# A change to a kernel

A Trainium2 kernel in raw Bass. Each change is traced through the code before it is run; then its result is given, and at the end why.

## The inputs

From the reference program:

~~~python
kernel_name = 'mk_gnn_resnorm_d4_gnn_r8_64c838'
~~~

The reference program's inputs, by name, type and shape:

~~~text
x: float32 [12500, 32]
src: int32 [200000]
dst: int32 [200000]
edge_attr_10: float32 [200000, 10]
edge_attr_3: float32 [200000, 3]
edge_weight: float32 [200000]
L1_gnn_W1: float32 [32, 48]
L1_gnn_b1: float32 [48]
L1_gnn_W2: float32 [48, 48]
L1_gnn_b2: float32 [48]
L1_gnn_Wl: float32 [48, 32]
L1_gnn_bl: float32 [32]
L2_gnn_W: float32 [32, 32]
L2_gnn_bias: float32 [32]
L3_gnn_W1: float32 [10, 16]
L3_gnn_W2: float32 [16, 896]
~~~

## The kernel

This version passes the check below.

~~~python
import numpy as np
import concourse.bass as bass
from concourse import mybir
F32 = mybir.dt.float32
BF16 = mybir.dt.bfloat16
I32 = mybir.dt.int32
ALU = mybir.AluOpType
ACT = mybir.ActivationFunctionType
AX = mybir.AxisListType
P = 128
N, E, D, H = 12500, 200000, 32, 48
NT = -(-N // P)
NP = NT * P
T = 1568
EP = T * P
C = 28
NIT = T // C // 2
C3 = 14
T3 = 2 * C3
NIT3 = T // T3
B3 = 7
NB = 14
NBLK = NT // NB
QE = 4 * P
RAD = 16
MUL, MOUT = 16, 8
WA, WB, WF = MUL * 24, MUL * 24, MUL * 8
SLOPE = (1.0 / 8.0 + 1.0 / 3.0) / 2.0
EPS = 1e-5
LAG = 2
TOKENS = 2
STOP = 4
PW_S, PW_V, INV_SQRT3, TANH_GAIN = 0.17677669529663687, 0.25, 0.5773502691896258, 1.593
RADIAL_SCALE = 2.0 ** 0.5 / 10.0 ** 0.5 / 16.0 ** 0.5
BIG = 3 * P + P + 4 + NT
class Chain:
    def __init__(self, eng, sem):
        self.eng, self.sem, self.base, self.k = eng, sem, 0, 0
    def inc(self, ins):
        ins.then_inc(self.sem, 1)
        self.k += 1
    def sync(self):
        self.eng.wait_ge(self.sem, self.base + self.k)
    def enter(self, i, per):
        self.start, self.per = self.k, per
        self.base, self.k = i * per + self.start, 0
    def leave(self, turns):
        assert self.k == self.per, (self.k, self.per)
        self.base, self.k = 0, self.start + turns * self.per
def bc(ap, axis, n):
    v = ap.unsqueeze(axis)
    shape = list(v.shape)
    shape[axis] = n
    return v.to_broadcast(shape)
def gnn(nc, x_in, src, dst, ea10, ea3, ew, W1, b1, W2, b2, Wl, bl, W3T, b3, R1, R2, cst, out, stop=4):
    from contextlib import ExitStack
    ctx = ExitStack()
    with ctx:
        def sb(name, shape, dt=F32):
            return ctx.enter_context(nc.sbuf_tensor(name, shape, dt))
        def ps(name, shape):
            return ctx.enter_context(nc.psum_tensor(name, shape, F32))
        def sem(name):
            return ctx.enter_context(nc.semaphore(name))
        def dram(name, shape, dt=F32):
            return nc.dram_tensor(name, shape, dt, kind="Internal").ap()
        tables = [x_in, dram("tab1", [NP, D]), dram("tab2", [NP, H]), dram("tab3", [NP, D]), dram("tab4", [NP, D])]
        width = [D, D, H, D, D]
        sums = [dram(f"sums{k}", [EP, width[k]]) for k in range(5)]
        radial_d = dram("radial", [P, T * P], BF16)
        cs = sb("cs", [P, BIG])
        ident, tri, before, iota = (cs[:, k * P:(k + 1) * P] for k in range(4))
        rows_of = [cs[:, 4 * P + k:4 * P + k + 1] for k in range(3)]
        edge0 = cs[:, 4 * P + 3:4 * P + 4]
        iota_b = sb("iota_b", [P, P], BF16)
        zero_b = sb("zero_b", [P, P], BF16)
        ones = sb("ones", [P, P])
        mask = sb("mask", [P, T])
        wgt = sb("wgt", [P, T])
        unit = sb("unit", [P, T * 3])
        big = sb("big", [P, 14080])
        grows = sb("grows", [P, 2 * C * H])
        idx = sb("idx", [P, 4 * C], I32)
        xs = sb("xs", [P, NT * D])
        own = sb("own", [P, NT * H])
        agg = sb("agg", [P, NT * H])
        carry = sb("carry", [P, H])
        fix = sb("fix", [P, H])
        same = sb("same", [P, P])
        firstd = sb("firstd", [P, 1])
        lastd = sb("lastd", [P, 1])
        ends = sb("ends", [P, NT], I32)
        end1 = sb("end1", [P, 1], I32)
        stat = sb("stat", [P, 8 * NT])
        posm = sb("posm", [P, NT])
        dinv = sb("dinv", [P, NT])
        blk1 = sb("blk1", [64, 96])
        blk2 = sb("blk2", [96, 96])
        blkl = sb("blkl", [96, 64])
        blk3 = sb("blk3", [64, 64])
        bias = sb("bias", [P, 2 * H + 2 * D])
        bias1, bias2 = bias[:, 0:H], bias[:, H:2 * H]
        biasl, bias3 = bias[:, 2 * H:2 * H + D], bias[:, 2 * H + D:]
        rw1 = sb("rw1", [10, P])
        rw1s = sb("rw1s", [10, RAD])
        wsp = sb("wsp", [P, 896], BF16)
        dstf = big[:, 0:T]
        dsti = big[:, T:2 * T].bitcast(I32)
        tmpi = big[:, 2 * T:3 * T].bitcast(I32)
        b_lo = big[:, 2 * T + T:3 * T + T // 2].bitcast(BF16)
        b_hi = big[:, 3 * T + T // 2:4 * T].bitcast(BF16)
        o = 4 * T
        onelo = [big[:, o + h * C * P // 2:o + (h + 1) * C * P // 2].bitcast(BF16) for h in range(2)]
        o += C * P
        onehi = [big[:, o + h * C * NT // 2:o + (h + 1) * C * NT // 2].bitcast(BF16) for h in range(2)]
        nrm = agg[:, 0:T]
        nrm2 = agg[:, T:2 * T]
        sq3 = own[:, 0:T * 3]
        w8 = big[:, 4 * T:4 * T + 896]
        wc = big[:, 4 * T + 896:4 * T + 1792]
        wb1 = big[:, 4 * T + 1792:4 * T + 2240].bitcast(BF16)
        wb2 = big[:, 4 * T + 2240:4 * T + 2688].bitcast(BF16)
        QC = C // 4
        emb = [big[0:10, h * QC * QE:(h + 1) * QC * QE] for h in range(2)]
        hres = [big[:, 2 * QC * QE + k * QE:2 * QC * QE + (k + 1) * QE] for k in range(2)]
        o = 2 * QC * QE + 2 * QE
        hspl = [big[:, o + h * QC * QE // 2:o + (h + 1) * QC * QE // 2].bitcast(BF16) for h in range(2)]
        o += QC * QE
        hmid = big[:, o:o + QE // 2].bitcast(BF16)
        stage_in = big[:, 0:NB * H]
        stage_T = big[:, 1024:1024 + 7 * P]
        work = big[:, 2048:2048 + NT * D]
        own48 = big[:, 5248:5248 + NT * H]
        rad = [big[:, h * C3 * P // 2:(h + 1) * C3 * P // 2].bitcast(BF16) for h in range(2)]
        o = C3 * P
        prod = [big[:, o + k * MUL * 72:o + (k + 1) * MUL * 72] for k in range(4)]
        o += 4 * MUL * 72
        xsc = [big[:, o + h * C3 * 64:o + h * C3 * 64 + C3 * 16] for h in range(2)]
        xve = [big[:, o + h * C3 * 64 + C3 * 16:o + (h + 1) * C3 * 64] for h in range(2)]
        o += 2 * C3 * 64
        pm = big[:, o:o + C3 * 48]
        o += C3 * 48
        pr = [big[:, o + h * C3 * 16:o + (h + 1) * C3 * 16] for h in range(2)]
        o += 2 * C3 * 16
        red = [agg[:, k * B3 * 72:(k + 1) * B3 * 72] for k in range(2)]
        sc = [own[:, k * B3 * 24:(k + 1) * B3 * 24] for k in range(2)]
        th = [own[:, (48 + k * 16) * B3:(64 + k * 16) * B3] for k in range(2)]
        vec = [own[:, (80 + k * 24) * B3:(104 + k * 24) * B3] for k in range(2)]
        msg = big[:, o:o + T3 * D]
        o += T3 * D
        assert o <= 14080, o
        bank = [ps(f"bank{k}", [P, 512]) for k in range(8)]
        hist = bank[0][:, 0:NT]
        s_cst, s_small, s_dst, s_ea, s_w8, s_x, s_bias = (sem(n) for n in (
            "s_cst", "s_small", "s_dst", "s_ea", "s_w8", "s_x", "s_bias"))
        s_v = sem("vector_chain")
        s_blk0, s_blk = sem("blocks_zeroed"), sem("blocks_loaded")
        s_sq, s_root = sem("square_ready"), sem("root_ready")
        s_setup = sem("setup_done")
        s_idx = [[sem(f"idx_in{k}{h}") for h in range(2)] for k in range(5)]
        s_g = [[sem(f"rows_in{k}{h}") for h in range(2)] for k in range(5)]
        s_scan = [sem(f"scanned{k}") for k in range(5)]
        s_st = [[sem(f"sums_out{k}{h}") for h in range(2)] for k in range(5)]
        s_tab = sem("table_out")
        s_fixmm, s_fixin, s_fixsum, s_fixout, s_node = (sem(n) for n in (
            "carry_summed", "fix_rows_in", "fix_added", "fix_rows_out", "node_rows_in"))
        s_ends = sem("ends_ready")
        s_one, s_hist, s_h0 = sem("onehot_ready"), sem("hist_done"), sem("hist_first")
        s_cum, s_cumd = sem("counts_ready"), sem("prefix_done")
        s_same, s_samed = sem("diag_ready"), sem("diag_done")
        s_stage, s_tp, s_tc, s_mm = sem("stage_in"), sem("transposed"), sem("transposed_copied"), sem("stage_mm")
        s_emb = [sem("emb_in0"), sem("emb_in1")]
        s_hmm, s_hact, s_hdone, s_hout = sem("h_mm"), sem("h_act"), sem("h_split"), [sem("h_out0"), sem("h_out1")]
        s_tabrdy = sem("table_ready")
        s_out = sem("out")
        s_rad = [sem("rad_in0"), sem("rad_in1")]
        s_wmm, s_mul, s_red, s_redc, s_sc, s_th = sem("w_mm"), sem("products"), sem("reduced"), sem("reduced_copied"), sem("scalars"), sem("tanh_ready")
        s_xc = sem("x_compact")
        s_gate = {e: sem(f"gate_{e}") for e in ("pool", "sp", "act", "pe", "dve")}
        def gate(eng, who, s, v):
            eng.wait_ge(s, v)
            eng.sem_inc(s_gate[who], 1)
        stores = 0
        block = ctx.enter_context(nc.Block())
        def rows(ap, k):
            return ap.rearrange("p (t f) -> p t f", f=k)
        sums_v = [s.rearrange("(p t) f -> p (t f)", p=P) for s in sums]
        npass = min(5, stop + 1) if stop > 1 else stop
        passes = list(range({1: 1, 2: 3, 3: 4, 4: 5}[stop]))
        @block.sync
        def _(sp):
            sp.dma_start(cs[:, :], cst).then_inc(s_cst, 16)
            sp.dma_start(dsti, dst).then_inc(s_dst, 16)
            sp.dma_start(wgt[:, :], ew).then_inc(s_ea, 16)
            sp.dma_start(unit[:, :], ea3).then_inc(s_ea, 16)
            for g in range(8):
                sp.dma_start(w8[g * RAD:(g + 1) * RAD, :], R2).then_inc(s_w8, 16)
            sp.dma_start(rw1s[:, :], R1).then_inc(s_small, 16)
            sp.dma_start(rows(xs[:, :], D), x_in.rearrange("(j p) f -> p j f", p=P)).then_inc(s_x, 16)
            for b, s in ((b1, bias1), (b2, bias2), (bl, biasl), (b3, bias3)):
                sp.dma_start(s, b.to_broadcast([P, b.shape[1]])).then_inc(s_bias, 16)
            sp.wait_ge(s_blk0, 1)
            for m, W, fi, fo in ((blk1, W1, D, H), (blk2, W2, H, H), (blkl, Wl, H, D), (blk3, W3T, D, D)):
                for q in range(2):
                    sp.dma_start(m[q * fi:(q + 1) * fi, q * fo:(q + 1) * fo], W).then_inc(s_blk, 16)
            def pass_traffic(k, f):
                src_v = src
                half = C * f
                for h in range(2):
                    sp.dma_start(idx[:, h * C:(h + 1) * C], src_v[:, h * C:(h + 1) * C]).then_inc(s_idx[k][h], 16)
                def turn(i, last):
                    for h in range(2):
                        gate(sp, "sp", s_scan[k], 2 * i + h + 1)
                        sp.dma_start(sums_v[k][:, bass.ds((2 * i + h) * half, half)],
                                     grows[:, h * half:(h + 1) * half]).then_inc(s_st[k][h], 16)
                        if not last:
                            sp.dma_start(idx[:, h * C:(h + 1) * C],
                                         src_v[:, bass.ds((2 * i + 2 + h) * C, C)]).then_inc(s_idx[k][h], 16)
                        if k == 1:
                            gate(sp, "sp", s_hdone, QC * (2 * i + h + 1))
                            sp.dma_start(radial_d[:, bass.ds((2 * i + h) * (C * P), C * P)], hspl[h]).then_inc(s_hout[h], 16)
                            if not last:
                                sp.dma_start(emb[h], ea10[:, bass.ds((2 * i + 2 + h) * (C * P), C * P)]).then_inc(s_emb[h], 16)
                if k == 1:
                    for h in range(2):
                        sp.dma_start(emb[h], ea10[:, h * C * P:(h + 1) * C * P]).then_inc(s_emb[h], 16)
                with sp.Fori(0, NIT - 1) as i:
                    turn(i, False)
                turn(NIT - 1, True)
            def table_out(k, n):
                sp.wait_ge(s_tabrdy, n)
                f = width[k]
                a = xs if k == 4 else own
                sp.dma_start(tables[k].rearrange("(j p) f -> p j f", p=P), rows(a[:, 0:NT * f], f)).then_inc(s_tab, 16)
            n = 0
            for k in passes:
                if k == 4:
                    def load_idx(i, h):
                        for q, ind in enumerate((src, dst)):
                            sp.dma_start(idx[:, (2 * h + q) * C3:(2 * h + q + 1) * C3],
                                         ind[:, bass.ds(i * T3 + h * C3, C3)]).then_inc(s_idx[4][h], 16)
                    def load_rad(i, h):
                        sp.dma_start(rad[h], radial_d[:, bass.ds(i * (T3 * P) + h * C3 * P, C3 * P)]).then_inc(s_rad[h], 16)
                    def store(i):
                        gate(sp, "sp", s_scan[4], i + 1)
                        sp.dma_start(sums_v[4][:, bass.ds(i * (T3 * D), T3 * D)], msg).then_inc(s_st[4][0], 16)
                    def turn(i, prev, more, more2):
                        if prev:
                            store(i - 1)
                        if more:
                            gate(sp, "sp", s_xc, 2 * i + 2 + TOKENS)
                            load_idx(i + 1, 1)
                            gate(sp, "sp", s_mul, i * T3 + C3)
                            load_rad(i + 1, 0)
                        if more2:
                            gate(sp, "sp", s_xc, 2 * i + 3 + TOKENS)
                            load_idx(i + 2, 0)
                        if more:
                            gate(sp, "sp", s_mul, i * T3 + T3)
                            load_rad(i + 1, 1)
                    for h in range(2):
                        load_idx(0, h)
                        load_rad(0, h)
                    gate(sp, "sp", s_xc, 1 + TOKENS)
                    load_idx(1, 0)
                    turn(0, False, True, True)
                    with sp.Fori(1, NIT3 - 2) as i:
                        turn(i, True, True, True)
                    turn(NIT3 - 2, True, True, False)
                    turn(NIT3 - 1, True, False, False)
                    store(NIT3 - 1)
                else:
                    pass_traffic(k, width[k])
                if k + 1 in passes:
                    table_out(k + 1, k + 1)
            sp.wait_ge(s_tabrdy, len(passes))
            sp.dma_start(out.rearrange("(j p) f -> p j f", p=P), rows(xs[:, :], D)).then_inc(s_out, 16)
            sp.wait_ge(s_out, 16)
        @block.gpsimd
        def _(pool):
            for k in passes:
                f = width[k]
                if k:
                    pool.wait_ge(s_tab, 16 * k)
                if k < 4:
                    def turn(i, first):
                        for h in range(2):
                            gate(pool, "pool", s_idx[k][h], 16 * i + 16)
                            if not first:
                                gate(pool, "pool", s_st[k][h], 16 * i)
                            for j in range(C):
                                pool.indirect_dma_start(
                                    grows[:, (h * C + j) * f:(h * C + j + 1) * f], None, tables[k],
                                    bass.IndirectOffsetOnAxis(idx[:, h * C + j:h * C + j + 1], 0)).then_inc(s_g[k][h], 16)
                    turn(0, True)
                    with pool.Fori(1, NIT) as i:
                        turn(i, False)
                    turns = NIT
                else:
                    with pool.Fori(0, NIT3) as i:
                        for h in range(2):
                            gate(pool, "pool", s_idx[4][h], 32 * i + 32)
                            gate(pool, "pool", s_xc, 2 * i + h - 1 + TOKENS)
                            for j in range(C3):
                                for q in range(2):
                                    at = ((h * C3 + j) * 2 + q)
                                    pool.indirect_dma_start(
                                        grows[:, at * D:(at + 1) * D], None, tables[4],
                                        bass.IndirectOffsetOnAxis(idx[:, (2 * h + q) * C3 + j:(2 * h + q) * C3 + j + 1], 0)
                                    ).then_inc(s_g[4][h], 16)
                    turns = NIT3
                for h in range(1 if k == 4 else 2):
                    pool.wait_ge(s_st[k][h], 16 * turns)
                if k == 0:
                    pool.wait_ge(s_ends, 1)
                pool.indirect_dma_start(fix[:, 0:f], None, sums[k], bass.IndirectOffsetOnAxis(end1[:, 0:1], 0)).then_inc(s_fixin, 16)
                pool.wait_ge(s_fixsum, k + 1)
                pool.indirect_dma_start(sums[k], bass.IndirectOffsetOnAxis(end1[:, 0:1], 0), fix[:, 0:f], None).then_inc(s_fixout, 16)
                pool.wait_ge(s_fixout, 16 * (k + 1))
                if k == 0:
                    pool.wait_ge(s_ends, 2)
                for j in range(NT):
                    pool.indirect_dma_start(agg[:, j * f:(j + 1) * f], None, sums[k],
                                            bass.IndirectOffsetOnAxis(ends[:, j:j + 1], 0)).then_inc(s_node, 16)
        @block.scalar
        def _(act):
            act.wait_ge(s_sq, 1)
            act.activation(nrm, nrm, ACT.Sqrt).then_inc(s_root, 1)
            roots = 1
            for k in passes:
                if k == 0:
                    act.wait_ge(s_sq, roots + 1)
                    act.activation(stat[:, NT:2 * NT], stat[:, 0:NT], ACT.Sqrt).then_inc(s_root, 1)
                    roots += 1
                if k == 1:
                    def turn(i, first):
                        for h in range(2):
                            if not first:
                                gate(act, "act", s_hout[h], 16 * i)
                            for q in range(QC):
                                n = (2 * i + h) * QC + q
                                gate(act, "act", s_hmm, n + 1)
                                pb = bank[2 + (h * QC + q) % 2][:, :]
                                act.activation(hspl[h][:, q * QE:(q + 1) * QE], pb, ACT.Relu, scale=RADIAL_SCALE).then_inc(s_hact, 1)
                                if not (first and h == 0 and q < 2):
                                    gate(act, "act", s_hdone, n - 1)
                                act.activation(hres[(h * QC + q) % 2], pb, ACT.Relu, scale=RADIAL_SCALE).then_inc(s_hact, 1)
                    turn(0, True)
                    with act.Fori(1, NIT) as i:
                        turn(i, False)
                if k == 4:
                    act.sem_inc(s_xc, TOKENS)
                    act.sem_inc(s_redc, TOKENS)
                    def compact(i, h, wait):
                        gate(act, "act", s_g[4][h], 16 * 2 * C3 * (i + 1))
                        if wait:
                            gate(act, "act", s_mul, i * T3 + h * C3 - C3)
                        g = rows(grows[:, h * C3 * 64:(h + 1) * C3 * 64], D)
                        act.copy(rows(xsc[h], 8), g[:, :, 0:8])
                        act.copy(rows(xve[h], 24), g[:, :, 8:32]).then_inc(s_xc, 1)
                    def batch(i, b):
                        n = 4 * i + b
                        gate(act, "act", s_red, B3 * n + B3)
                        if not (isinstance(i, int) and n < 2):
                            gate(act, "act", s_sc, 2 * n - 2)
                        act.copy(red[b % 2], bank[4 + b % 2][:, 0:B3 * 72]).then_inc(s_redc, 1)
                        gate(act, "act", s_sc, 2 * n + 1)
                        act.activation(rows(th[b % 2], 16), rows(sc[b % 2], 24)[:, :, 0:16], ACT.Tanh).then_inc(s_th, 1)
                    def turn(i, first, last):
                        if not first:
                            batch(i - 1, 3)
                        compact(i, 1, not first)
                        batch(i, 0)
                        batch(i, 1)
                        if not last:
                            compact(i + 1, 0, True)
                        batch(i, 2)
                    compact(0, 0, False)
                    turn(0, True, False)
                    with act.Fori(1, NIT3 - 1) as i:
                        turn(i, False, False)
                    turn(NIT3 - 1, False, True)
                    batch(NIT3 - 1, 3)
                for st in {0: [], 1: [0], 2: [1, 2], 3: [3], 4: []}[k]:
                    fi = (D, H, H, D)[st]
                    with act.Fori(0, NBLK) as b:
                        gate(act, "act", s_tp, st * NBLK + b + 1)
                        act.copy(stage_T[0:2 * fi, 0:4 * P], bank[0][0:2 * fi, :])
                        act.copy(stage_T[0:2 * fi, 4 * P:7 * P], bank[1][0:2 * fi, 0:3 * P]).then_inc(s_tc, 1)
                if k != 1:
                    act.wait_ge(s_sq, roots + 1)
                    act.activation(stat[:, NT:2 * NT], stat[:, 0:NT], ACT.Sqrt).then_inc(s_root, 1)
                    roots += 1
        @block.vector
        def _(v):
            ch = Chain(v, s_v)
            TT, TS = v.tensor_tensor, v.tensor_scalar
            def step(ins):
                ch.inc(ins)
                ch.sync()
            for m in (blk1, blk2, blkl, blk3):
                last = v.memset(m[:, :], 0.0)
            ch.inc(last)
            ch.sync()
            v.sem_inc(s_blk0, 1)
            v.wait_ge(s_cst, 16)
            v.wait_ge(s_dst, 16)
            step(v.tensor_copy(dstf, dsti))
            v.tensor_copy(iota_b[:, :], iota)
            v.memset(mask[:, 0:1], 0.0)
            v.tensor_copy(firstd[:, :], dstf[:, 0:1])
            v.tensor_copy(lastd[:, :], dstf[:, T - 1:T])
            TT(mask[:, 1:T], dstf[:, 1:T], dstf[:, 0:T - 1], ALU.is_equal)
            step(v.tensor_single_scalar(tmpi, dsti, 7, ALU.logical_shift_right))
            step(v.tensor_copy(b_hi, tmpi))
            step(v.tensor_single_scalar(tmpi, dsti, 127, ALU.bitwise_and))
            step(v.tensor_copy(b_lo, tmpi))
            step(TS(agg[:, 0:T], dstf, firstd[:, 0:1], None, ALU.is_equal))
            step(v.tensor_reduce(stat[:, 0:1], agg[:, 0:T], axis=AX.X, op=ALU.add))
            step(TS(stat[:, 1:2], stat[:, 0:1], edge0, -1.0, ALU.add, ALU.add))
            v.tensor_copy(end1[:, :], stat[:, 1:2])
            step(TS(same[:, :], ident, firstd[:, 0:1], None, ALU.mult))
            v.memset(ones[:, :], 1.0).then_inc(s_same, 1)
            v.wait_ge(s_samed, 1)
            step(TS(same[:, :], bank[1][:, 0:P], lastd[:, 0:1], None, ALU.is_equal))
            TT(same[:, :], same[:, :], before, ALU.mult).then_inc(s_ends, 1)
            v.wait_ge(s_ea, 32)
            step(TT(sq3, unit[:, :], unit[:, :], ALU.mult))
            v.tensor_reduce(nrm2, rows(sq3, 3), axis=AX.X, op=ALU.add)
            v.tensor_reduce(nrm, rows(sq3, 3), axis=AX.X, op=ALU.add).then_inc(s_sq, 1)
            def refine(y, d, t):
                step(v.reciprocal(y, y))
                step(TT(t, y, y, ALU.mult))
                step(TT(t, t, d, ALU.mult))
                step(TS(t, t, -0.5, 1.5, ALU.mult, ALU.add))
                step(TT(y, y, t, ALU.mult))
            v.wait_ge(s_w8, 128)
            wv = w8.rearrange("p (k u w) -> p k u w", k=7, u=MUL)
            ab = wc[:, 0:WA].rearrange("p (u c) -> p u c", c=24)
            pb_ = wc[:, WA:WA + WB].rearrange("p (u c) -> p u c", c=24)
            fv = wc[:, WA + WB:896].rearrange("p (u c) -> p u c", c=8)
            for blk, dest, at, scale in ((0, ab, 0, PW_S), (2, ab, 8, PW_S), (4, ab, 16, PW_V),
                                         (1, pb_, 0, PW_S), (3, pb_, 8, PW_S), (6, pb_, 16, PW_V * 1.5 ** 0.5)):
                TS(dest[:, :, at:at + 8], wv[:, blk, :, :], scale, None, ALU.mult)
            step(TS(fv, wv[:, 6, :, :], -PW_V * 1.5 ** 0.5 / 3.0, None, ALU.mult))
            step(v.scalar_tensor_tensor(out=fv, in0=wv[:, 5, :, :], scalar=PW_V * INV_SQRT3, in1=fv, op0=ALU.mult, op1=ALU.add))
            step(v.tensor_copy(wb1, wc))
            step(TT(wc, wc, wb1, ALU.subtract))
            step(v.tensor_copy(wb2, wc))
            step(TT(wc, wc, wb2, ALU.subtract))
            step(TS(wsp[:, :], wc, rows_of[2], None, ALU.mult))
            step(v.scalar_tensor_tensor(out=wsp[:, :], in0=wb2, scalar=rows_of[1], in1=wsp[:, :], op0=ALU.mult, op1=ALU.add))
            step(v.scalar_tensor_tensor(out=wsp[:, :], in0=wb1, scalar=rows_of[0], in1=wsp[:, :], op0=ALU.mult, op1=ALU.add))
            v.wait_ge(s_small, 16)
            step(v.tensor_copy(rw1[:, :].rearrange("k (g r) -> k g r", g=8), bc(rw1s[:, :], 1, 8)))
            v.wait_ge(s_root, 1)
            refine(nrm, nrm2, own[:, 0:T])
            step(TT(rows(unit[:, :], 3), rows(unit[:, :], 3), bc(nrm, 2, 3), ALU.mult))
            v.memset(zero_b[:, :], 0.0).then_inc(s_h0, 1)
            roots = 1
            def scans(k, f, rowsbuf, i, h, cols):
                m = mask[:, bass.ds((2 * i + h) * cols, cols)]
                for c in range(f):
                    last = v.tensor_tensor_scan(out=rowsbuf[:, :, c], data0=m, data1=rowsbuf[:, :, c],
                                                initial=carry[:, c:c + 1], op0=ALU.mult, op1=ALU.add)
                step(last)
                step(v.tensor_copy(carry[:, 0:f], rowsbuf[:, cols - 1, :]))
                v.sem_inc(s_scan[k], 1)
            def newton_norm(x):
                nonlocal roots
                x3, w3 = rows(x, D), rows(work, D)
                s0, s1, s2, s3 = (stat[:, q * NT:(q + 1) * NT] for q in range(4))
                step(v.tensor_reduce(s2, x3, axis=AX.X, op=ALU.add))
                step(TS(s2, s2, 1.0 / D, None, ALU.mult))
                step(TT(x3, x3, bc(s2, 2, D), ALU.subtract))
                step(TT(work, x, x, ALU.mult))
                step(v.tensor_reduce(s2, w3, axis=AX.X, op=ALU.add))
                TS(s0, s2, 1.0 / D, EPS, ALU.mult, ALU.add).then_inc(s_sq, 1)
                roots += 1
                v.wait_ge(s_root, roots)
                refine(s1, s0, s3)
                step(TT(x3, x3, bc(s1, 2, D), ALU.mult))
            for k in passes:
                f = width[k]
                step(v.memset(carry[:, :], 0.0))
                if k < 4:
                    half = C * f
                    def body(i, h):
                        g = rows(grows[:, h * half:(h + 1) * half], f)
                        v.wait_ge(s_g[k][h], 16 * C * (i + 1))
                        if k == 0:
                            step(TT(g, g, bc(wgt[:, bass.ds((2 * i + h) * C, C)], 2, f), ALU.mult))
                        else:
                            v.sem_inc(s_gate["dve"], 1)
                        scans(k, f, g, i, h, C)
                        if k == 0:
                            gate(v, "dve", s_hist, 2 * i + 1)
                            lo = b_lo[:, bass.ds((2 * i + h) * C, C)]
                            hi = b_hi[:, bass.ds((2 * i + h) * C, C)]
                            TT(onelo[h].rearrange("p (t c) -> p t c", c=P), bc(lo, 2, P), bc(iota_b[:, :], 1, C), ALU.is_equal)
                            TT(onehi[h].rearrange("p (t c) -> p t c", c=NT), bc(hi, 2, NT), bc(iota_b[:, 0:NT], 1, C), ALU.is_equal).then_inc(s_one, 1)
                        if k == 1:
                            for q in range(QC):
                                n = (2 * i + h) * QC + q
                                hs = hspl[h][:, q * QE:(q + 1) * QE]
                                hr = hres[(h * QC + q) % 2]
                                v.wait_ge(s_hact, 2 * n + 2)
                                step(TT(hr, hr, hs, ALU.subtract))
                                step(v.tensor_copy(hmid, hr))
                                v.tensor_copy(hs[32:64, :], hmid[32:64, :])
                                TT(hs[96:128, :], hr[96:128, :], hmid[96:128, :], ALU.subtract).then_inc(s_hdone, 1)
                    per = {0: 6, 1: 2 * (2 + 2 * QC), 2: 4, 3: 4}[k]
                    with v.Fori(0, NIT) as i:
                        ch.enter(i, per)
                        for h in range(2):
                            body(i, h)
                    ch.leave(NIT)
                else:
                    def project(i, h):
                        v.wait_ge(s_xc, 2 * i + h + 1 + TOKENS)
                        v.sem_inc(s_gate["dve"], 1)
                        xv4 = xve[h].rearrange("p (t u i) -> p t u i", u=MUL, i=3)
                        pm4 = pm.rearrange("p (t u i) -> p t u i", u=MUL, i=3)
                        nv = rows(unit[:, bass.ds(i * (T3 * 3) + h * C3 * 3, C3 * 3)], 3)
                        step(TT(pm4, xv4, bc(nv, 2, MUL), ALU.mult))
                        step(v.tensor_reduce(rows(pr[h], MUL), pm4, axis=AX.X, op=ALU.add))
                    def products(i, t):
                        h, th_ = t // C3, t % C3
                        q = t % 2
                        pk = prod[t % 4].rearrange("p (u c) -> p u c", c=72)
                        v.wait_ge(s_wmm, i * T3 + t + 1)
                        TT(pk[:, :, 0:24], bank[q][:, 0:WA].rearrange("p (u c) -> p u c", c=24),
                           bc(xsc[h][:, th_ * MUL:(th_ + 1) * MUL], 2, 24), ALU.mult)
                        TT(pk[:, :, 24:48], bank[2 + q][:, 0:WB].rearrange("p (u c) -> p u c", c=24),
                           bc(pr[h][:, th_ * MUL:(th_ + 1) * MUL], 2, 24), ALU.mult)
                        TT(pk[:, :, 48:72].rearrange("p u (i w) -> p u i w", i=3),
                           bc(bank[2 + q][:, WB:512].rearrange("p (u w) -> p u w", w=8), 2, 3),
                           bc(xve[h][:, th_ * 48:(th_ + 1) * 48].rearrange("p (u i) -> p u i", i=3), 3, 8),
                           ALU.mult).then_inc(s_mul, 1)
                    def scalars(i, b):
                        r = rows(red[b % 2], 72)
                        v.wait_ge(s_redc, 4 * i + b + 1 + TOKENS)
                        TT(rows(sc[b % 2], 24), r[:, :, 0:24], r[:, :, 24:48], ALU.add).then_inc(s_sc, 1)
                    def messages(i, b, wait):
                        n = 4 * i + b
                        r, s_, t_, e_ = (rows(a[b % 2], w) for a, w in ((red, 72), (sc, 24), (th, 16), (vec, 24)))
                        cols = bass.ds(i * T3 + b * B3, B3)
                        mg = rows(msg, D)[:, b * B3:(b + 1) * B3, :]
                        mv = mg[:, :, 8:32].rearrange("p t (w i) -> p t i w", i=3)
                        if wait:
                            gate(v, "dve", s_st[4][0], 16 * i)
                        v.wait_ge(s_th, n + 1)
                        v.scalar_tensor_tensor(out=mg[:, :, 0:8], in0=t_[:, :, 0:8], scalar=TANH_GAIN, in1=bc(wgt[:, cols], 2, 8),
                                               op0=ALU.mult, op1=ALU.mult)
                        ch.inc(v.scalar_tensor_tensor(out=t_[:, :, 8:16], in0=t_[:, :, 8:16], scalar=TANH_GAIN,
                                                      in1=bc(wgt[:, cols], 2, 8), op0=ALU.mult, op1=ALU.mult))
                        e4 = e_.rearrange("p t (i w) -> p t i w", i=3)
                        nb = rows(unit[:, bass.ds(i * (T3 * 3) + b * B3 * 3, B3 * 3)], 3)
                        step(TT(e4, bc(s_[:, :, 16:24], 2, 3), bc(nb, 3, 8), ALU.mult))
                        step(TT(e_, e_, r[:, :, 48:72], ALU.add))
                        TT(mv, e4, bc(t_[:, :, 8:16], 2, 3), ALU.mult).then_inc(s_sc, 1)
                    def scan_part(i, part):
                        m = mask[:, bass.ds(i * T3, T3)]
                        mr = rows(msg, D)
                        if part == 0:
                            v.wait_ge(s_sc, 8 * i + 8)
                            v.sem_inc(s_gate["dve"], 1)
                        for c in range(part * 8, part * 8 + 8):
                            last = v.tensor_tensor_scan(out=mr[:, :, c], data0=m, data1=mr[:, :, c],
                                                        initial=carry[:, c:c + 1], op0=ALU.mult, op1=ALU.add)
                        if part == 3:
                            step(last)
                            step(v.tensor_copy(carry[:, 0:D], mr[:, T3 - 1, :]))
                            v.sem_inc(s_scan[4], 1)
                    def turn(i, first, last):
                        for t in range(T3):
                            products(i, t)
                            if not first and t == LAG:
                                scalars(i - 1, 3)
                            if not first and t == LAG + 1:
                                messages(i - 1, 3, False)
                            if not first and LAG + 1 <= t < LAG + 5:
                                scan_part(i - 1, t - LAG - 1)
                            for b in range(3):
                                if t == (b + 1) * B3 + LAG:
                                    scalars(i, b)
                                if t == (b + 1) * B3 + LAG + 1:
                                    messages(i, b, b == 0 and not first)
                            if t == C3 - 2:
                                project(i, 1)
                            if t == T3 - 1 and not last:
                                project(i + 1, 0)
                    project(0, 0)
                    turn(0, True, False)
                    per, start = 4 * 3 + 2 + 4, ch.k
                    with v.Fori(1, NIT3 - 1) as i:
                        ch.per, ch.start = per, start
                        ch.base, ch.k = (i - 1) * per + start, 0
                        turn(i, False, False)
                    ch.leave(NIT3 - 2)
                    turn(NIT3 - 1, False, True)
                    scalars(NIT3 - 1, 3)
                    messages(NIT3 - 1, 3, False)
                    for part in range(4):
                        scan_part(NIT3 - 1, part)
                if k == 0:
                    v.wait_ge(s_hist, 2 * NIT + 2)
                    cnt = stat[:, 2 * NT:3 * NT]
                    step(v.tensor_copy(cnt, hist))
                    v.sem_inc(s_cum, 1)
                    step(TS(posm[:, :], cnt, 1.0, None, ALU.min))
                    TS(stat[:, 0:NT], cnt, 1.0, None, ALU.add).then_inc(s_sq, 1)
                    v.wait_ge(s_cumd, 1)
                    step(v.tensor_copy(stat[:, 3 * NT:4 * NT], bank[1][:, NT:2 * NT]))
                    step(v.memset(stat[:, 5 * NT:6 * NT], 1.0))
                    step(v.tensor_tensor_scan(out=stat[:, 4 * NT:5 * NT], data0=stat[:, 5 * NT:6 * NT], data1=stat[:, 3 * NT:4 * NT],
                                              initial=0.0, op0=ALU.mult, op1=ALU.add))
                    step(TT(stat[:, 4 * NT:5 * NT], stat[:, 4 * NT:5 * NT], stat[:, 3 * NT:4 * NT], ALU.subtract))
                    step(TT(stat[:, 4 * NT:5 * NT], stat[:, 4 * NT:5 * NT], bank[1][:, 0:NT], ALU.add))
                    step(TS(stat[:, 4 * NT:5 * NT], stat[:, 4 * NT:5 * NT], -1.0, 0.0, ALU.add, ALU.max))
                    v.tensor_copy(ends[:, :], stat[:, 4 * NT:5 * NT]).then_inc(s_ends, 1)
                    roots += 1
                    v.wait_ge(s_root, roots)
                    step(v.tensor_copy(dinv[:, :], stat[:, NT:2 * NT]))
                    refine(dinv[:, :], stat[:, 0:NT], stat[:, 5 * NT:6 * NT])
                v.wait_ge(s_fixin, 16 * (k + 1))
                v.wait_ge(s_fixmm, k + 1)
                TT(fix[:, 0:f], fix[:, 0:f], bank[7][:, 0:f], ALU.add).then_inc(s_fixsum, 1)
                v.wait_ge(s_node, 16 * NT * (k + 1))
                if k == 0:
                    v.wait_ge(s_x, 16)
                    v.wait_ge(s_bias, 64)
                a3 = rows(agg[:, 0:NT * f], f)
                o3 = rows(own[:, 0:NT * f], f)
                step(TT(a3, a3, bc(posm[:, :], 2, f), ALU.mult))
                if k == 0:
                    step(v.scalar_tensor_tensor(out=xs[:, :], in0=xs[:, :], scalar=2.0, in1=agg[:, 0:NT * D], op0=ALU.mult, op1=ALU.add))
                    newton_norm(xs[:, :])
                    step(TT(o3, rows(xs[:, :], D), bc(dinv[:, :], 2, D), ALU.mult))
                elif k < 4:
                    for st in {1: [0], 2: [1, 2], 3: [3]}[k]:
                        fi, fo = ((D, H), (H, H), (H, D), (D, D))[st]
                        per = {0: 6, 1: 5, 2: 3, 3: 6}[st]
                        with v.Fori(0, NBLK) as b:
                            ch.enter(b, per)
                            n = st * NBLK + b
                            si = rows(stage_in[:, 0:NB * fi], fi)
                            a = rows(agg[:, bass.ds(b * (NB * fi), NB * fi)], fi)
                            o_ = rows(own[:, bass.ds(b * (NB * fi), NB * fi)], fi)
                            dv = dinv[:, bass.ds(b * NB, NB)]
                            if st == 2:
                                ch.inc(v.tensor_copy(si, a))
                            else:
                                step(TT(si, a, o_, ALU.add))
                                ch.inc(TT(si, si, bc(dv, 2, fi), ALU.mult))
                            ch.sync()
                            v.sem_inc(s_stage, 1)
                            v.wait_ge(s_mm, n + 1)
                            v.sem_inc(s_gate["dve"], 1)
                            for part, (bk, c0, cn) in enumerate(((2, 0, 8), (3, 8, 6))):
                                pv = rows(bank[bk][:, 0:cn * fo], fo)
                                if st == 0 or st == 1:
                                    bb = bias1 if st == 0 else bias2
                                    w_ = rows(work[:, c0 * fo:(c0 + cn) * fo], fo)
                                    last = TT(w_, pv, bc(bb, 1, cn), ALU.add)
                                else:
                                    bb = biasl if st == 2 else bias3
                                    w_ = rows(work[:, c0 * fo:(c0 + cn) * fo], fo)
                                    last = TT(w_, pv, bc(bb, 1, cn), ALU.add)
                            step(last)
                            wk = work[:, 0:NB * fo]
                            if st in (0, 1):
                                dst_t = own48 if st == 0 else agg
                                dd = dst_t[:, bass.ds(b * (NB * fo), NB * fo)]
                                if st == 0:
                                    step(v.scalar_tensor_tensor(out=wk, in0=wk, scalar=SLOPE, in1=wk, op0=ALU.mult, op1=ALU.max))
                                    step(TT(rows(dd, fo), rows(wk, fo), bc(dv, 2, fo), ALU.mult))
                                    step(v.memset(stat[:, 7 * NT:7 * NT + 1], 0.0))
                                else:
                                    step(v.scalar_tensor_tensor(out=dd, in0=wk, scalar=SLOPE, in1=wk, op0=ALU.mult, op1=ALU.max))
                                    step(v.memset(stat[:, 7 * NT:7 * NT + 1], 0.0))
                            else:
                                xx = xs[:, bass.ds(b * (NB * fo), NB * fo)]
                                if st == 3:
                                    step(TS(wk, wk, 0.0, None, ALU.max))
                                    step(v.memset(stat[:, 7 * NT:7 * NT + 1], 0.0))
                                step(TT(xx, xx, wk, ALU.add))
                        ch.leave(NBLK)
                    if k == 1:
                        step(v.tensor_copy(own[:, :], own48))
                    if k >= 2:
                        newton_norm(xs[:, :])
                    if k == 2:
                        step(TT(rows(own[:, 0:NT * D], D), rows(xs[:, :], D), bc(dinv[:, :], 2, D), ALU.mult))
                else:
                    step(TT(xs[:, :], xs[:, :], agg[:, 0:NT * D], ALU.add))
                    newton_norm(xs[:, :])
                v.sem_inc(s_tabrdy, 1)
        @block.tensor
        def _(pe):
            pe.wait_ge(s_same, 1)
            pe.wait_ge(s_cst, 16)
            pe.matmul(bank[1][:, 0:P], ones[:, :], same[:, :], start=True, stop=True).then_inc(s_samed, 1)
            for k in passes:
                f = width[k]
                if k == 0:
                    pe.wait_ge(s_h0, 1)
                    pe.matmul(hist, zero_b[:, :], zero_b[:, 0:NT], start=True, stop=False).then_inc(s_hist, 1)
                    with pe.Fori(0, NIT) as i:
                        for h in range(2):
                            gate(pe, "pe", s_one, 2 * i + h + 1)
                            for j in range(C):
                                last = pe.matmul(hist, onelo[h][:, j * P:(j + 1) * P], onehi[h][:, j * NT:(j + 1) * NT],
                                                 start=False, stop=False)
                            last.then_inc(s_hist, 1)
                    pe.matmul(hist, zero_b[:, :], zero_b[:, 0:NT], start=False, stop=True).then_inc(s_hist, 1)
                    pe.wait_ge(s_cum, 1)
                    cnt = stat[:, 2 * NT:3 * NT]
                    pe.matmul(bank[1][:, 0:NT], tri, cnt, start=True, stop=True)
                    pe.matmul(bank[1][:, NT:2 * NT], ones[:, :], cnt, start=True, stop=True).then_inc(s_cumd, 1)
                if k == 1:
                    def turn(i, first):
                        for h in range(2):
                            gate(pe, "pe", s_emb[h], 16 * i + 16)
                            for q in range(QC):
                                n = (2 * i + h) * QC + q
                                if not (first and h == 0 and q < 2):
                                    gate(pe, "pe", s_hact, 2 * (n - 1))
                                pe.matmul(bank[2 + (h * QC + q) % 2][:, :], rw1[:, :], emb[h][:, q * QE:(q + 1) * QE],
                                          start=True, stop=True).then_inc(s_hmm, 1)
                    turn(0, True)
                    with pe.Fori(1, NIT) as i:
                        turn(i, False)
                if k == 4:
                    def weights(i, t):
                        h = t // C3
                        if t % C3 == 0:
                            gate(pe, "pe", s_rad[h], 16 * i + 16)
                        lt = rad[h][:, (t % C3) * P:(t % C3 + 1) * P]
                        pe.matmul(bank[t % 2][:, 0:WA], lt, wsp[:, 0:WA], start=True, stop=True)
                        pe.matmul(bank[2 + t % 2][:, :], lt, wsp[:, WA:896], start=True, stop=True).then_inc(s_wmm, 1)
                    def reduce(i, t):
                        b, j = t // B3, t % B3
                        if j == 0:
                            gate(pe, "pe", s_redc, 4 * i + b - 1 + TOKENS)
                        for u in range(MUL):
                            last = pe.matmul(bank[4 + b % 2][:, j * 72:(j + 1) * 72], ident, prod[t % 4][:, u * 72:(u + 1) * 72],
                                             start=(u == 0), stop=(u == MUL - 1))
                        last.then_inc(s_red, 1)
                    def turn(i, last):
                        for t in range(T3):
                            gate(pe, "pe", s_mul, i * T3 + t + 1)
                            if t + 2 < T3:
                                weights(i, t + 2)
                            elif not last:
                                weights(i + 1, t + 2 - T3)
                            reduce(i, t)
                    weights(0, 0)
                    weights(0, 1)
                    with pe.Fori(0, NIT3 - 1) as i:
                        turn(i, False)
                    turn(NIT3 - 1, True)
                pe.wait_ge(s_scan[k], NIT3 if k == 4 else 2 * NIT)
                pe.matmul(bank[7][:, 0:f], same[:, :], carry[:, 0:f], start=True, stop=True).then_inc(s_fixmm, 1)
                for st in {0: [], 1: [0], 2: [1, 2], 3: [3], 4: []}[k]:
                    fi, fo = ((D, H), (H, H), (H, D), (D, D))[st]
                    wb = (blk1, blk2, blkl, blk3)[st]
                    if st == 0:
                        pe.wait_ge(s_blk, 128)
                    with pe.Fori(0, NBLK) as b:
                        gate(pe, "pe", s_stage, st * NBLK + b + 1)
                        for q in range(7):
                            last = pe.transpose(bank[q // 4][0:2 * fi, (q % 4) * P:(q % 4 + 1) * P],
                                                stage_in[:, q * 2 * fi:(q + 1) * 2 * fi], ident)
                        last.then_inc(s_tp, 1)
                        gate(pe, "pe", s_tc, st * NBLK + b + 1)
                        for q in range(7):
                            last = pe.matmul(bank[2 + q // 4][:, (q % 4) * 2 * fo:(q % 4 + 1) * 2 * fo],
                                             stage_T[0:2 * fi, q * P:(q + 1) * P], wb[:, :], start=True, stop=True)
                        last.then_inc(s_mm, 1)
def kernel(x, src, dst, edge_attr_10, edge_attr_3, edge_weight, L1_gnn_W1, L1_gnn_b1, L1_gnn_W2, L1_gnn_b2,
           L1_gnn_Wl, L1_gnn_bl, L2_gnn_W, L2_gnn_bias, L3_gnn_W1, L3_gnn_W2):
    import numpy as _np
    import concourse.bacc as _bacc
    from concourse.bass_utils import run_bass_kernel_spmd as _run
    def edges(a, fill):
        a = _np.asarray(a)
        a = _np.concatenate([a, _np.full((EP - E,) + a.shape[1:], fill, a.dtype)])
        return a.reshape((P, T) + a.shape[1:])
    cst = _np.zeros((P, BIG), _np.float32)
    cst[:, 0:P] = _np.eye(P)
    cst[:, P:2 * P] = _np.triu(_np.ones((P, P)))
    cst[:, 2 * P:3 * P] = _np.triu(_np.ones((P, P)), 1)
    cst[:, 3 * P:4 * P] = _np.arange(P)
    parts = [0] * 16 + [1] * 16 + [0] * 16 + [1] * 16 + [2] * 16 + [-1] * 16 + [0] * 16 + [-1] * 16
    for k in range(3):
        cst[:, 4 * P + k] = _np.array([q == k for q in parts])
    cst[:, 4 * P + 3] = _np.arange(P) * T
    x = _np.asarray(x)
    arrays = {
        "x": _np.concatenate([x, _np.zeros((NP - N, D), x.dtype)]),
        "src": edges(src, 0), "dst": edges(dst, N),
        "ea10": _np.ascontiguousarray(edges(edge_attr_10, 0).transpose(2, 1, 0).reshape(10, T * P)),
        "ea3": edges(edge_attr_3, 1).reshape(P, T * 3), "ew": edges(edge_weight, 0),
        "W1": L1_gnn_W1, "b1": _np.asarray(L1_gnn_b1).reshape(1, H), "W2": L1_gnn_W2, "b2": _np.asarray(L1_gnn_b2).reshape(1, H),
        "Wl": L1_gnn_Wl, "bl": _np.asarray(L1_gnn_bl).reshape(1, D), "W3T": _np.ascontiguousarray(_np.asarray(L2_gnn_W).T),
        "b3": _np.asarray(L2_gnn_bias).reshape(1, D), "R1": L3_gnn_W1, "R2": L3_gnn_W2, "cst": cst,
    }
    arrays = {f"in_{n}": _np.ascontiguousarray(a) for n, a in arrays.items()}
    nc = _bacc.Bacc("TRN2", target_bir_lowering=False, num_devices=1)
    args = [nc.dram_tensor(n, a.shape, mybir.dt.from_np(a.dtype), kind="ExternalInput").ap() for n, a in arrays.items()]
    args.append(nc.dram_tensor("out_x", (NP, D), F32, kind="ExternalOutput").ap())
    gnn(nc, *args, stop=STOP)
    r = _run(nc, [arrays], core_ids=[0])
    return r.results[0]["out_x"][0:N]
~~~

## The check

Each version is built for the chip and then run in the instruction-level simulator with its race detector on. The run must end, and the outputs must be finite and agree with the reference within bounds. A version can fail by a data race, a semaphore race, a deadlock, NaN or inf, wrong values, a read of memory that it has not written, or a refusal by the build. The simulator fills memory that was never written with NaN and refuses most reads of bytes that still belong to an earlier tile.

## Change 1, to the kernel above

~~~diff
--- before.py
+++ after.py
@@ -11,14 +11,14 @@
 N, E, D, H = 12500, 200000, 32, 48
 NT = -(-N // P)
 NP = NT * P
-T = 1568
+T = 1584
 EP = T * P
-C = 28
+C = 24
 NIT = T // C // 2
-C3 = 14
+C3 = 12
 T3 = 2 * C3
 NIT3 = T // T3
-B3 = 7
+B3 = 6
 NB = 14
 NBLK = NT // NB
 QE = 4 * P
@@ -115,7 +115,7 @@
         onehi = [big[:, o + h * C * NT // 2:o + (h + 1) * C * NT // 2].bitcast(BF16) for h in range(2)]
         nrm = agg[:, 0:T]
         nrm2 = agg[:, T:2 * T]
-        sq3 = own[:, 0:T * 3]
+        sq3 = big[:, 4 * T + 2688:4 * T + 2688 + T * 3]
         w8 = big[:, 4 * T:4 * T + 896]
         wc = big[:, 4 * T + 896:4 * T + 1792]
         wb1 = big[:, 4 * T + 1792:4 * T + 2240].bitcast(BF16)
@@ -133,7 +133,7 @@
         own48 = big[:, 5248:5248 + NT * H]
         rad = [big[:, h * C3 * P // 2:(h + 1) * C3 * P // 2].bitcast(BF16) for h in range(2)]
         o = C3 * P
-        prod = [big[:, o + k * MUL * 72:o + (k + 1) * MUL * 72] for k in range(4)]
+        prod = [big[:, o + k * 2 * MUL * 72:o + (k + 1) * 2 * MUL * 72] for k in range(2)]
         o += 4 * MUL * 72
         xsc = [big[:, o + h * C3 * 64:o + h * C3 * 64 + C3 * 16] for h in range(2)]
         xve = [big[:, o + h * C3 * 64 + C3 * 16:o + (h + 1) * C3 * 64] for h in range(2)]
@@ -360,7 +360,7 @@
                         act.copy(rows(xve[h], 24), g[:, :, 8:32]).then_inc(s_xc, 1)
                     def batch(i, b):
                         n = 4 * i + b
-                        gate(act, "act", s_red, B3 * n + B3)
+                        gate(act, "act", s_red, B3 // 2 * n + B3 // 2)
                         if not (isinstance(i, int) and n < 2):
                             gate(act, "act", s_sc, 2 * n - 2)
                         act.copy(red[b % 2], bank[4 + b % 2][:, 0:B3 * 72]).then_inc(s_redc, 1)
@@ -527,7 +527,7 @@
                     def products(i, t):
                         h, th_ = t // C3, t % C3
                         q = t % 2
-                        pk = prod[t % 4].rearrange("p (u c) -> p u c", c=72)
+                        pk = prod[t // 2 % 2][:, t % 2 * MUL * 72:(t % 2 + 1) * MUL * 72].rearrange("p (u c) -> p u c", c=72)
                         v.wait_ge(s_wmm, i * T3 + t + 1)
                         TT(pk[:, :, 0:24], bank[q][:, 0:WA].rearrange("p (u c) -> p u c", c=24),
                            bc(xsc[h][:, th_ * MUL:(th_ + 1) * MUL], 2, 24), ALU.mult)
@@ -741,10 +741,11 @@
                         pe.matmul(bank[2 + t % 2][:, :], lt, wsp[:, WA:896], start=True, stop=True).then_inc(s_wmm, 1)
                     def reduce(i, t):
                         b, j = t // B3, t % B3
-                        if j == 0:
+                        if j == 1:
                             gate(pe, "pe", s_redc, 4 * i + b - 1 + TOKENS)
+                        pv = prod[t // 2 % 2].rearrange("p (t u c) -> p t u c", t=2, c=72)
                         for u in range(MUL):
-                            last = pe.matmul(bank[4 + b % 2][:, j * 72:(j + 1) * 72], ident, prod[t % 4][:, u * 72:(u + 1) * 72],
+                            last = pe.matmul(bank[4 + b % 2][:, (j - 1) * 72:(j + 1) * 72], ident, pv[:, :, u, :],
                                              start=(u == 0), stop=(u == MUL - 1))
                         last.then_inc(s_red, 1)
                     def turn(i, last):
@@ -754,7 +755,8 @@
                                 weights(i, t + 2)
                             elif not last:
                                 weights(i + 1, t + 2 - T3)
-                            reduce(i, t)
+                            if t % 2:
+                                reduce(i, t)
                     weights(0, 0)
                     weights(0, 1)
                     with pe.Fori(0, NIT3 - 1) as i:
~~~

### Trace

**1. Diff, hunk by hunk.**
- Constants: T 1584, C 24, NIT 33, C3 12, T3 24, NIT3 66, B3 6, and so QC 6. These touch every slice of `big`, `agg`, `own`, `grows` and `idx`, and all loop trips.
- `sq3` moves from `own` to `big[4T+2688 : 4T+2688+3T]`.
- `prod` becomes two double slots in the same 4608 columns.
- `batch`: the `s_red` threshold becomes 3n+3.
- `products`: new index of the slot.
- `reduce`: runs on odd t, `s_redc` gate at j == 1, moving operand `pv[:, :, u, :]`, 144 output columns in bank 4 or 5.
- PE `turn`: `reduce` is called only for odd t.

**2. Divisions.** 1584 = 33·48 = 66·24. C·P = 3072 = QC·QE = 6·512. B3·4 = 24 = T3. `grows` holds 2304 columns, and pass 4 needs 24·64 = 1536. The loops cover every column.

**3. `sq3`.** 3T = 4752 exceeds `own`'s 98·48 = 4704, hence the move. The new range is 9024..13776, inside 14080. `w8`, `wc`, `wb1` and `wb2` occupy 6336..9024, disjoint from it. Pass 0's `onelo` is 6336..9408 and `onehi` 9408..11760, overlapping `sq3`. Could a one-hot write reach it too early? The same engine reads `sq3` in two reduces; the second increments `s_sq`, and `v.wait_ge(s_root, 1)` sits before the one-hots. Closed. `nrm2` ends at 3168 in `agg`, which fits.

**4. Padding.** Pads are now 2752 edges. Partition 126 starts at 199584 (416 real edges) and 127 starts at 201168, all pads with dst 12500. For 127, the count of first is 1584, so `end1` = 201168+1584−1 = 202751, its last row. `same` adds partition 126's carry there, since its lastd is 12500. Real nodes end earlier. Node 12500 is cut by `[0:N]`. All counts stay exact in fp32.

**5. Product slots.** The slot for t is (t//2%2, t%2), the same columns as t%4, and 24 is a multiple of 4. Products(t) overwrites t−4. It waits for `s_wmm` t+1, posted by weights(t) in PE turn t−2. Before that PE has issued the odd reduces up to t−3. For t=6, reduce(3) covers 2 and 3; for t=7, weights(7) is in turn 5 before reduce(5), and reduce(3) covers 3. The Trainium skill states that matmuls start and complete in program order, so the slot is free. Closed.

**6. `s_red` and `s_redc`.** Reduces at t=1,3,5 give 3 increments per batch; batch n waits 3n+3. First batch 3, a middle one n=8: 27, last n=263: 792 = 66·12. Batches are 6 long, so no pair crosses one. The gate at j == 1 asks 4i+b−1+2, meaning batches up to n−2 were copied, and nothing writes the bank at j = 0. Outputs (j−1)·72..(j+1)·72 end at 432, under 512. Each pair's start flag clears bits of earlier finished columns, whose data remain.

**7. Operand legality.** `pv[:, :, u, :]` is [P, 2, 72] with steps 1152 and 1; partitions come from dim 0. Output is [P, 144] flat. The element counts agree, and 144 fp32 columns is within one bank. The Trainium skill does not say that the shapes must match in rank.

**8. Vector turn in pass 4.** Scalars at t = 8, 14, 20, messages at 9, 15, 21; carried over ones at 2 and 3, scan parts at 3..6. Project h=1 at t=10 precedes t=12. Compact(i+1,0) asks `s_mul` 24i+12 and comes after batch(i,1), whose scalars run at t=14. Messages(i,0) at t=9 waits for the store of i−1, whose scan ended at t=6. Chain: 4·3+2+4 still holds. No cycle appears.

**9. Pass 4 layout.** `rad` 0..1536, `prod` ..6144, `xsc`/`xve` ..7680, `pm` ..8256, `pr` ..8640, `msg` ..9408. It fits.

**10. Pass 1 layout.** `emb` 0..6144, `hres` 6144..7168, `hspl[0]` 7168..8704, `hspl[1]` 8704..10240, `hmid` ..10496. The node stage of the same pass uses `stage_in` 0..672, `stage_T` 1024..1920, `work` 2048..5184 and `own48` 5248..9952. With the old QC 7, `hspl[1]` was 9984..11776, beyond `own48`'s end by 32 columns. Now `own48` covers 8704..9952 of it. Who reads `hspl[1]` last? In turn(32) SP issues `sp.dma_start(radial_d[...], hspl[h]).then_inc(s_hout[h], 16)` with h = 1.

**11. Is that read ordered before the `own48` write?** `s_hout[1]` ends at 528. Its only waiter is act's `gate(act, "act", s_hout[h], 16 * i)`, with i at most 32, so 512. The last store is waited for by nobody directly. Indirectly: pool waits `s_st[1][1]` ≥ 528, but that sums store is issued in the turn before the radial store of h = 1, so its completion says nothing about a later DMA. SP's next DMA is `table_out(2, 2)`, after `s_tabrdy` ≥ 2, which vector posts only after the stage. Vector reaches stage 0 through `s_fixin`, `s_fixmm` and `s_node`, all from pool and PE, none behind `s_hout`.
`hspl[0]`'s last store differs: it is issued before the sums store of h = 1, so a later completion on that queue covers its reads.

**12. Collision.** In st 0, vector writes `own48[:, b*672 ...]`: b = 5 is 8608..9280 and b = 6 is 9280..9952. Both lie in `hspl[1]` while the last radial store may still read it. In time, 98 node gathers separate them, so values would probably be right, but nothing orders the two.

**13. Remaining places.** The h ring of pass 1: QC is even, (h·QC+q)%2 alternates, `s_hact` 2(n−1) and `s_hdone` n−1 still name slot n−2, and per = 2·(2+12) matches the body. Last `emb` loads are waited for by PE.

**14. Weighing.** The pair-wise reduce, `sq3`, padding and counts hold. The finding is the unordered DMA read of `hspl[1]` against vector's write of `own48` in pass 1, opened by the smaller QC. A race detector going by order should report it; one going by time might miss it. A build refusal over the operand's rank is a lesser risk. Forecast: a data race.

Verdict before the run: it fails with a data race (chance of passing: 25 in 100).

### Result

The version failed with a data race.

~~~text
RaceCondition: Single-core race (core 0)
WRITE(big) without proper synchronization with prior op READ(big) that updates h_out1 to 528, but this WRITE only waited on h_out1 >= 512. The prior op is SDMA packets on HWDGE queue of SP (qSPDynamicHW) engines 0,1,2,3,4,5,6,7,8,9,10,11,12,13,14,15 (#422 on engine 0).
Prior Instruction I-210 :  SP DMACopy out=[dt.bfloat16@radial_set+199680:[[202752, 128], [1, 3072]]] in=[dt.bfloat16@big_set+17408:[[28160, 128], [1, 3072]]] queue=qSPDynamicHW mode=Copy oob_is_err=True cce_op=AluOpType.bypass single_packet=False ant_dge_precooked=True  update:S[h_out1]+=16
Current Instruction I-4497 : DVE TensorTensor out=[dt.float32@big_set:R[DVE_tmp_4504][[14080, 128], [1, 672]]] in=[dt.float32@big_set+2048:[[14080, 128], [1, 672]], dt.float32@dinv_set:R[DVE_tmp_4478][[98, 128], [1, 14], [0, 48]]] op=AluOpType.mult  update:S[vector_chain]++1
~~~

## Trying a fix

Steps 11 and 12 found it: I-210 is the final store from `hspl[1]` (bf16 offset 17408, column 8704), raising `h_out1` to 528; I-4497 is vector's `own48` write, ordered only behind 512. Vector needs the last count before stage 0; `hspl[0]` is covered by later completions.

~~~diff
--- before.py
+++ after.py
@@ -639,4 +639,6 @@
                     step(TT(o3, rows(xs[:, :], D), bc(dinv[:, :], 2, D), ALU.mult))
                 elif k < 4:
+                    if k == 1:
+                        v.wait_ge(s_hout[1], 16 * NIT)
                     for st in {1: [0], 2: [1, 2], 3: [3]}[k]:
                         fi, fo = ((D, H), (H, H), (H, D), (D, D))[st]
~~~

16 * NIT is 528, the final value of `s_hout[1]`, so every store from `hspl[1]` has finished before any `own48` write. SP issues that store without needing stage 0, so no cycle forms, and the chain counts are unchanged. The remaining risk is pass 4, where the paired reduce with its three-dimensional moving operand may not have been simulated yet; its slots, thresholds and bank columns recount correctly. A pass is likely. Chance of passing: 84 in 100.

The patched version passed the check.

The pass confirms the added wait: the full count of `s_hout[1]` now precedes stage 0. The patch cures the fault and keeps all of the change; the patched version was not run on a chip. What it gives up is any overlap of stage 0 with that store. By the layout, `hspl[1]` could instead move to 10496..12032, clear of `own48`; that was not tried.

## Why change 1 failed

Columns that an SP DMA reads may be overwritten by a compute engine only after a wait that shows the read is over: one for that DMA's own full count, or for the full count of a later DMA on the same rings, since within one ring a later packet's write comes after an earlier packet's read. Here the write was ordered only behind 512 of 528, and no later DMA was waited for before it. Before the change, layout alone protected these lines.

On a chip the order is missing too. The Trainium skill's DMA page gives only the full semaphore count as proof of landing. The fix traffic and 98 node gathers come between, so actual damage looks improbable; not run.

The trace in hindsight. The forecast was right, and by the real cause. Steps 10 and 11 decided it.

Step 12 is false in one detail: "Both lie in `hspl[1]`". b = 5 is 8608..9280, so its first 96 columns lie in `hspl[0]` and only 8704..9280 in `hspl[1]`; b = 6 lies wholly inside. Step 11 overstates with "none behind `s_hout`": `s_fixmm` comes after act's gate at 512, and only the last count, 528, is behind none of the three. Step 1 is false where it says that the constants touch every slice of `big` and all loop trips: `stage_in`, `stage_T`, `work` and `own48` keep their columns, and the `NBLK` loops keep their seven trips. `hspl[1]` moved into a range that stood still.

The result settles step 14's doubts: the build accepted the `pv[:, :, u, :]` operand, and the checker goes by order despite the gathers between. The failing run does not test the values of the paired reduce, but the patched version passes with it. The trace named no second fault, and none showed.

To carry over. When a chunk size changes in a kernel that overlays phases on one buffer, recompute each region's start and end. For every new overlap, find what orders the last access of the old phase before the first write of the new one. For an SP DMA ahead of a compute engine's write that is its full count or the full count of a later DMA on the same rings. The gates that guard reuse of a buffer inside its own loop can stop one trip short of that.
